# A change to a kernel

A Trainium2 kernel in Tile for eight cores. Each change is traced through the code before it is run; then its result is given, and at the end why.

## The reference

~~~python
import numpy as np
import jax
import jax.numpy as jnp
def _softmax(x, axis=-1):
    return jax.nn.softmax(x, axis=axis)
def _gelu(x):
    return jax.nn.gelu(x, approximate=True)
def _silu(x):
    return jax.nn.silu(x)
def _sigmoid(x):
    return jax.nn.sigmoid(x)
def _layernorm(x, axis=-1, eps=1e-05):
    m = jnp.mean(x, axis=axis, keepdims=True)
    v = jnp.var(x, axis=axis, keepdims=True)
    return (x - m) / jnp.sqrt(v + eps)
def _scatter_add(tgt, idx, src, axis=0):
    return tgt.at[idx].add(src)
def _segment_sum(src, seg, n):
    return jax.ops.segment_sum(src, seg, n)
kernel_name = 'mk_prb_d1_jaxref_r4_9d6eb3'
def setup_float32(seed: int=0):
    np.random.seed(seed)
    _w = jnp.asarray
    def _L0_attn_setup():
        import jax, jax.numpy as jnp
        import numpy as np
        N_HEAD = 16
        MA_K = 0.02
        LEAKY_SLOPE = 0.02
        NEG_INF = -1000000000.0
        def _heads(t, H):
            B, T, C = t.shape
            return t.reshape(B, T, H, C // H).transpose(0, 2, 1, 3)
        key = jax.random.key(0)
        k1, k2, k3, k4 = jax.random.split(key, 4)
        B, T, C = (2, 512, 256)
        x = jax.random.normal(k1, (B, T, C), dtype=jnp.float32)
        s = 1.0 / np.sqrt(C)
        W_attn = jax.random.normal(k2, (C, 2 * C), dtype=jnp.float32) * s
        W_k2 = jax.random.normal(k3, (C, C), dtype=jnp.float32) * s
        W_proj = jax.random.normal(k4, (C, C), dtype=jnp.float32) * s
        return {'x': x, 'W_attn': W_attn, 'W_k2': W_k2, 'W_proj': W_proj}
    _L0_attn_in = _L0_attn_setup()
    def _L0_ffn_setup():
        import jax, jax.numpy as jnp
        import numpy as np
        DIM = 256
        def _reference_tuple_inner(x, W_r, W_k, W_v, mu_r, mu_k):
            B, T, C = x.shape
            x_prev = jnp.concatenate([jnp.zeros((B, 1, C), x.dtype), x[:, :-1, :]], axis=1)
            xr = mu_r * x + (1.0 - mu_r) * x_prev
            xk = mu_k * x + (1.0 - mu_k) * x_prev
            r = jax.nn.sigmoid(jnp.einsum('btc,dc->btd', xr, W_r))
            k = jnp.einsum('btc,dc->btd', xk, W_k)
            k_act = jnp.square(jax.nn.relu(k))
            out = r * jnp.einsum('btc,dc->btd', k_act, W_v)
            new_state = x[:, -1, :]
            return (out, new_state)
        key = jax.random.key(0)
        ks = jax.random.split(key, 6)
        B, T, C = (8, 512, DIM)
        x = jax.random.normal(ks[0], (B, T, C), dtype=jnp.float32)
        s = 1.0 / np.sqrt(C)
        W_r = jax.random.uniform(ks[1], (C, C), jnp.float32, -s, s)
        W_k = jax.random.uniform(ks[2], (C, C), jnp.float32, -s, s)
        W_v = jax.random.uniform(ks[3], (C, C), jnp.float32, -s, s)
        mu_r = jax.random.uniform(ks[4], (C,), jnp.float32)
        mu_k = jax.random.uniform(ks[5], (C,), jnp.float32)
        return {'x': x, 'W_r': W_r, 'W_k': W_k, 'W_v': W_v, 'mu_r': mu_r, 'mu_k': mu_k}
    _L0_ffn_in = _L0_ffn_setup()
    _d = {'L0_attn_x': _L0_attn_in['x'], 'L0_attn_W_attn': _L0_attn_in['W_attn'], 'L0_attn_W_k2': _L0_attn_in['W_k2'], 'L0_attn_W_proj': _L0_attn_in['W_proj'], 'L0_ffn_W_r': _L0_ffn_in['W_r'], 'L0_ffn_W_k': _L0_ffn_in['W_k'], 'L0_ffn_W_v': _L0_ffn_in['W_v'], 'L0_ffn_mu_r': _L0_ffn_in['mu_r'], 'L0_ffn_mu_k': _L0_ffn_in['mu_k']}
    _x0 = _d['L0_attn_x']
    _d['L0_attn_x'] = jax.random.normal(jax.random.fold_in(jax.random.key(0), 1), (4, 2048, 256), dtype=_x0.dtype)
    del _x0
    return _d
def reference_float32(L0_attn_x, L0_attn_W_attn, L0_attn_W_k2, L0_attn_W_proj, L0_ffn_W_r, L0_ffn_W_k, L0_ffn_W_v, L0_ffn_mu_r, L0_ffn_mu_k):
    def _L0_attn_ref(x, W_attn, W_k2, W_proj):
        import jax, jax.numpy as jnp
        import numpy as np
        N_HEAD = 16
        MA_K = 0.02
        LEAKY_SLOPE = 0.02
        NEG_INF = -1000000000.0
        def _heads(t, H):
            B, T, C = t.shape
            return t.reshape(B, T, H, C // H).transpose(0, 2, 1, 3)
        B, T, C = x.shape
        H = N_HEAD
        d = C // H
        scale = 1.0 / jnp.sqrt(jnp.asarray(d, x.dtype))
        qk = x @ W_attn
        q, k = jnp.split(qk, 2, axis=-1)
        q = _heads(q, H)
        k = _heads(k, H)
        v = _heads(x, H)
        scores = jnp.einsum('bhtd,bhsd->bhts', q, k) * scale
        causal = jnp.tril(jnp.ones((T, T), dtype=bool))
        scores = jnp.where(causal, scores, NEG_INF)
        attn = jax.nn.softmax(scores, axis=-1)
        y = jnp.einsum('bhts,bhsd->bhtd', attn, v)
        e = v[:, :, 1:, :] - y[:, :, :-1, :]
        k2 = _heads(x[:, :-1, :] @ W_k2, H)
        q2 = q[:, :, 1:, :]
        qa = -jax.nn.leaky_relu(-q2 * scale, negative_slope=LEAKY_SLOPE)
        ka = jax.nn.sigmoid(MA_K * (k2 * scale))
        w = jnp.einsum('bhtd,bhsd->bhts', qa, ka)
        w = jnp.tril(w)
        y2 = jnp.einsum('bhts,bhsd->bhtd', w, e)
        y2 = jnp.concatenate([jnp.zeros_like(y2[:, :, :1, :]), y2], axis=2)
        def merge(t):
            return t.transpose(0, 2, 1, 3).reshape(B, T, C)
        return merge(y) @ W_proj + merge(y2) @ W_proj
    def _L0_ffn_ref(x, W_r, W_k, W_v, mu_r, mu_k):
        import jax, jax.numpy as jnp
        import numpy as np
        DIM = 256
        def _reference_tuple_inner(x, W_r, W_k, W_v, mu_r, mu_k):
            B, T, C = x.shape
            x_prev = jnp.concatenate([jnp.zeros((B, 1, C), x.dtype), x[:, :-1, :]], axis=1)
            xr = mu_r * x + (1.0 - mu_r) * x_prev
            xk = mu_k * x + (1.0 - mu_k) * x_prev
            r = jax.nn.sigmoid(jnp.einsum('btc,dc->btd', xr, W_r))
            k = jnp.einsum('btc,dc->btd', xk, W_k)
            k_act = jnp.square(jax.nn.relu(k))
            out = r * jnp.einsum('btc,dc->btd', k_act, W_v)
            new_state = x[:, -1, :]
            return (out, new_state)
        return _reference_tuple_inner(x, W_r, W_k, W_v, mu_r, mu_k)[0]
    x = L0_attn_x
    xn = _layernorm(x, axis=-1)
    x = x + _L0_attn_ref(xn, L0_attn_W_attn, L0_attn_W_k2, L0_attn_W_proj) + _L0_ffn_ref(xn, L0_ffn_W_r, L0_ffn_W_k, L0_ffn_W_v, L0_ffn_mu_r, L0_ffn_mu_k)
    return x
_drawn_inputs = setup_float32
def setup_float32(seed=0):
    import zlib
    import numpy as np
    out = dict(_drawn_inputs(seed))
    spreads = {}
    factors = {'L0_attn_W_k2': 64.0,
     'L0_ffn_W_r': 8.0,
     'L0_ffn_W_k': 8.0,
     'L0_ffn_W_v': 8.0,
     'L0_ffn_mu_r': 8.0,
     'L0_ffn_mu_k': 8.0,
     'L0_attn_W_attn': 8.0,
     'L0_attn_W_proj': 6.532}
    for name, (base, spread) in spreads.items():
        noise = np.random.default_rng([zlib.crc32(name.encode()), seed]).standard_normal(out[name].shape)
        drawn = base * np.exp(spread * noise) if base else spread * noise
        out[name] = jnp.asarray(drawn.astype(out[name].dtype))
    for name, factor in factors.items():
        out[name] = (out[name] * factor).astype(out[name].dtype)
    return out
def setup_inputs():
    return {k: jnp.asarray(v).astype(jnp.bfloat16) for k, v in setup_float32(0).items()}
def reference(**inputs):
    out = reference_float32(**{k: v.astype(jnp.float32) for k, v in inputs.items()})
    return jax.tree.map(lambda v: v.astype(jnp.bfloat16), out)
~~~

## The kernel

This version passes the check below.

~~~python
import collections
import contextlib
import ml_dtypes
import numpy as np
from concourse import mybir
import concourse.bass as bass
from concourse.kernels.custom_comms.mesh import tile_mesh_allgather_device, tile_mesh_alltoall_device
AF = mybir.ActivationFunctionType
ALU = mybir.AluOpType
AX = mybir.AxisListType
BF = mybir.dt.bfloat16
F32 = mybir.dt.float32
RG = [list(range(8))]
NEG = -1.0e30
class Ring:
    def __init__(self, n=3):
        self.n, self.i, self.free, self.pend = n, 0, [0.0] * n, []
    def take(self):
        s = self.i % self.n
        self.i += 1
        self.pend.append(s)
        return s
    def at(self, d=0):
        return self.free[(self.i + d) % self.n]
    def done(self, t):
        for s in self.pend:
            self.free[s] = t
        self.pend = []
class Lane:
    def __init__(self):
        self.q = collections.deque()
        self.ready = 0.0
def input_shard_spec():
    return {}
def kernel(tc, ins, outs):
    nc = tc.nc
    x = ins["L0_attn_x"]
    Wa, Wk2, Wp = ins["L0_attn_W_attn"], ins["L0_attn_W_k2"], ins["L0_attn_W_proj"]
    Wr, Wk, Wv = ins["L0_ffn_W_r"], ins["L0_ffn_W_k"], ins["L0_ffn_W_v"]
    mur, muk = ins["L0_ffn_mu_r"], ins["L0_ffn_mu_k"]
    out = outs[0]
    pid = nc.partition_id()
    b = pid // 2
    hf = pid % 2
    edge = np.ones((8, 16), np.float32)
    edge[0, 0:4] = 0.0
    edge_t = nc.inline_tensor(edge)
    bf = ml_dtypes.bfloat16
    r = np.arange(128)
    ident_t = nc.inline_tensor(np.eye(128, dtype=np.float32).astype(bf))
    pos = 64 * np.arange(2)[None, :, None] + (r % 64)[:, None, None]
    mlo_n = np.where(r[None, None, :] > pos, NEG, 0.0)
    mhi_n = np.where(r[None, None, :] < pos, NEG, 0.0)
    i64_n = ((r % 64)[:, None] == np.arange(64)[None, :]).astype(np.float32)
    mask_t = nc.inline_tensor(np.concatenate([mlo_n.reshape(128, 256), mhi_n.reshape(128, 256), i64_n], axis=1).astype(np.float32).astype(bf))
    kb_n = (r % 32 == 16).astype(np.float32)[:, None]
    sm_n = np.broadcast_to((r // 32)[:, None, None, None] == np.arange(4)[None, None, :, None], (128, 2, 4, 16)).reshape(128, 128)
    cf_t = nc.inline_tensor(np.concatenate([kb_n, sm_n.astype(np.float32)], axis=1).astype(np.float32))
    es = contextlib.ExitStack()
    with es:
        cst = es.enter_context(tc.sbuf_pool(name="cst", bufs=1))
        wk = es.enter_context(tc.sbuf_pool(name="wk", bufs=2))
        ptp = es.enter_context(tc.sbuf_pool(name="ptp", bufs=5))
        ps_m = es.enter_context(tc.psum_pool(name="ps_m", bufs=2))
        ps_e = es.enter_context(tc.psum_pool(name="ps_e", bufs=3))
        ps_v = es.enter_context(tc.psum_pool(name="ps_v", bufs=1))
        ring = Ring()
        def misc(shape, dt=F32):
            ring.take()
            return ps_e.tile(shape, dt, name="pe")
        xall = cst.tile([128, 4, 4, 256], BF, name="xall")
        xa = [xall[:, k] for k in range(4)]
        xv = [cst.tile([128, 4, 128], BF, name=f"xv{k}") for k in range(4)]
        wq_s = cst.tile([128, 2, 128], BF, name="wq_s")
        wk_s = cst.tile([128, 2, 128], BF, name="wk_s")
        wk2_s = cst.tile([128, 2, 128], BF, name="wk2_s")
        wp = cst.tile([128, 2, 256], BF, name="wp")
        def ld_x(k, eng):
            src = x[bass.ds(b, 1), 512 * k:512 * (k + 1), :].rearrange("o (i p) c -> p (o i) c", p=128)
            eng.dma_start(out=xa[k], in_=src)
        ident = cst.tile([128, 128], BF, name="ident")
        msk = cst.tile([128, 576], BF, name="msk")
        cf = cst.tile([128, 129], F32, name="cf")
        ld_x(0, nc.sync)
        nc.sync.dma_start(out=ident[:], in_=ident_t[:, :])
        nc.sync.dma_start(out=cf[:], in_=cf_t[:, :])
        nc.scalar.dma_start(out=wk_s[:], in_=Wa[:, bass.ds(hf * 128 + 256, 128)].rearrange("(c p) n -> p c n", p=128))
        nc.scalar.dma_start(out=wq_s[:], in_=Wa[:, bass.ds(hf * 128, 128)].rearrange("(c p) n -> p c n", p=128))
        nc.scalar.dma_start(out=msk[:], in_=mask_t[:, :])
        nc.scalar.dma_start(out=wk2_s[:], in_=Wk2[:, bass.ds(hf * 128, 128)].rearrange("(c p) n -> p c n", p=128))
        for k in range(4):
            if k:
                ld_x(k, nc.sync)
            src = x[bass.ds(b, 1), 512 * k:512 * (k + 1), bass.ds(hf * 128, 128)].rearrange("o (i p) c -> p (o i) c", p=128)
            nc.sync.dma_start(out=xv[k][:], in_=src)
        nc.sync.dma_start(out=wp[:], in_=Wp[:, :].rearrange("(c p) n -> p c n", p=128))
        wf_s = {}
        for nm, W in (("r", Wr), ("k", Wk), ("v", Wv)):
            t = cst.tile([128, 2, 256], BF, name=f"wf_s{nm}")
            nc.sync.dma_start(out=t[:], in_=W[:, :].rearrange("(c p) n -> p c n", p=128))
            wf_s[nm] = t
        mu_s = cst.tile([128, 2, 2], BF, name="mu_s")
        with nc.allow_non_contiguous_dma(reason="small"):
            nc.sync.dma_start(out=mu_s[:, 0, :], in_=mur[:].rearrange("(c p) -> p c", p=128))
            nc.sync.dma_start(out=mu_s[:, 1, :], in_=muk[:].rearrange("(c p) -> p c", p=128))
        xo = cst.tile([128, 4, 2, 256], BF, name="xo")
        for bb in range(4):
            src = x[bb, :, :].rearrange("(k t) d -> t k d", t=512)[bass.ds(pid * 64, 64), :, :]
            nc.sync.dma_start(out=xo[64 * (bb % 2):64 * (bb % 2) + 64, :, bb // 2, :], in_=src)
        xp = cst.tile([16, 256], BF, name="xp")
        nc.sync.dma_start(out=xp[0:4, :], in_=x[:, bass.ds((pid * 64 + 2047) % 2048, 1), :].rearrange("b o d -> (b o) d"))
        for k in range(1, 4):
            nc.sync.dma_start(out=xp[4 * k:4 * k + 4, :], in_=x[:, bass.ds(pid * 64 + (512 * k - 1), 1), :].rearrange("b o d -> (b o) d"))
        edge_s = cst.tile([16, 1], F32, name="edge_s")
        with nc.allow_non_contiguous_dma(reason="small"):
            nc.sync.dma_start(out=edge_s[:], in_=edge_t[bass.ds(pid, 1), :].rearrange("o p -> p o"))
        i64 = msk[:, 512:576]
        def mlo(x, q):
            return msk[64 * x:64 * x + 64, 128 * q:128 * q + 128]
        def mhi(x, q):
            return msk[64 * x:64 * x + 64, 256 + 128 * q:384 + 128 * q]
        kbias = cf[:, 0:1]
        smask = cf[:, 1:129]
        pads = {}
        for name in ("wkp", "wqp", "wk2p"):
            pads[name] = cst.tile([128, 2, 8, 32], BF, name=name)
            nc.vector.memset(pads[name][:], 0.0)
        wqp, wkp, wk2p = pads["wqp"], pads["wkp"], pads["wk2p"]
        def padw(dst, src):
            nc.vector.tensor_copy(dst[:, :, :, 0:16], src[:].rearrange("p c (h d) -> p c h d", d=16))
        mpad = cst.tile([128, 2, 4, 256], BF, name="mpad")
        nc.vector.memset(mpad[:], 0.0)
        phalf = cst.tile([128, 16], F32, name="phalf")
        nc.vector.memset(phalf[:], -0.5)
        vaug = [cst.tile([128, 4 * 8 * 17 + 32 - 17], BF, name=f"vaug{k}") for k in range(4)]
        for k in range(4):
            nc.gpsimd.memset(vaug[k][:, 16:544:17], 1.0)
            nc.gpsimd.memset(vaug[k][:, 544:], 0.0)
        vsh = cst.tile([128, 16, 128], BF, name="vsh")
        nc.gpsimd.memset(vsh[:, 15, :], 0.0)
        sbd = cst.tile([128, 4, 128], BF, name="sbd")
        qbd = [cst.tile([128, 4, 512], BF, name=f"qbd{G}") for G in range(2)]
        qbm = [cst.tile([128, 2, 512], BF, name=f"qbm{G}") for G in range(2)]
        for t in qbm:
            nc.vector.memset(t[:], 0.0)
        wqz = cst.tile([128, 2, 2, 8, 32], BF, name="wqz")
        ebt = [cst.tile([128, 128], BF, name=f"eb{i}") for i in range(2)]
        def late_memsets():
            for G in range(2):
                nc.gpsimd.memset(qbd[G][:], 0.0)
        def stats(src, n, parts, name):
            st = wk.tile([parts, n, 6], F32, name=name + "st")
            mv = cst.tile([parts, n, 2], F32, name=name + "mv")
            rs = cst.tile([parts, n], F32, name=name + "rs")
            def part(lo, hi):
                for i in range(lo, hi):
                    nc.vector.bn_stats(st[:, i, :], src[:, i, :])
                for i in range(lo, hi):
                    nc.vector.bn_aggr(mv[:, i, :], st[:, i, :])
            def fin():
                nc.vector.tensor_scalar(rs[:], mv[:, :, 1], 1e-5, None, op0=ALU.add)
                nc.gpsimd.tensor_tensor(rs[:], rs[:], phalf[0:parts, 0:n], op=ALU.pow)
            return mv, rs, part, fin
        xnT = [cst.tile([128, 2, 512], BF, name=f"xnT{k}") for k in range(4)]
        qT = [[cst.tile([128, 512], BF, name=f"qT{G}_{k}") for k in range(4)] for G in range(2)]
        qa = [[cst.tile([128, 512], BF, name=f"qa{G}_{k}") for k in range(4)] for G in range(2)]
        kT = [[cst.tile([128, 512], BF, name=f"kT{G}_{k}") for k in range(4)] for G in range(2)]
        kaT = [[cst.tile([128, 512], BF, name=f"kaT{G}_{k}") for k in range(4)] for G in range(2)]
        kat = [cst.tile([128, 4, 256], BF, name=f"kat{k}") for k in range(4)]
        vc = cst.tile([128, 16, 128], BF, name="vc")
        def prologue(k):
            mv, rs, part, fin = stats(xa[k], 4, 128, f"ln{k}")
            for i in (0, 2):
                part(i, i + 2)
                if k:
                    yield 0, 0, 850, 0
            fin()
            if k:
                yield 0, 0, 100, 1500
            if k == 0:
                padw(wkp, wk_s)
                padw(wqp, wq_s)
            xn = wk.tile([128, 4, 256], BF, name="xn")
            for i in range(4):
                nc.vector.tensor_scalar(xn[:, i, :], xa[k][:, i, :], mv[:, i, 0:1], rs[:, i:i + 1], op0=ALU.subtract, op1=ALU.mult)
                if k and i % 2 == 1:
                    yield 0, 0, 520, 0
            for i in range(4):
                nc.gpsimd.tensor_scalar(vc[:, 4 * k + i, :], xv[k][:, i, :], mv[:, i, 0:1], rs[:, i:i + 1], op0=ALU.subtract, op1=ALU.mult)
            nc.gpsimd.tensor_copy(vaug[k][:, 0:544].rearrange("p (i h d) -> p i h d", i=4, h=8)[:, :, :, 0:16], vc[:, 4 * k:4 * k + 4, :].rearrange("p i (h d) -> p i h d", d=16))
            yield
            for c in range(2):
                tp = misc([128, 512], BF)
                for i in range(4):
                    nc.tensor.transpose(tp[:, 128 * i:128 * i + 128], xn[:, i, 128 * c:128 * c + 128], ident[:])
                if k == 0 and c == 0:
                    nc.vector.tensor_copy(xnT[k][:, c, :], tp[:])
                else:
                    nc.scalar.copy(xnT[k][:, c, :], tp[:])
                yield
            def proj(w, G):
                pq = misc([128, 512], F32)
                for c in range(2):
                    nc.tensor.matmul(pq[:], w[:, c, 4 * G:4 * G + 4, :].rearrange("p h d -> p (h d)"), xnT[k][:, c, :], start=(c == 0), stop=(c == 1))
                return pq
            for G in range(2):
                pk = proj(wkp, G)
                nc.scalar.activation(kT[G][k][:], pk[:], AF.Identity, bias=kbias)
                yield
                pq = proj(wqp, G)
                if k == 0:
                    nc.vector.tensor_copy(qT[G][k][:], pq[:])
                else:
                    nc.scalar.copy(qT[G][k][:], pq[:])
                nc.scalar.activation(qa[G][k][:], pq[:], AF.Relu, scale=-0.245)
                ql = wk.tile([128, 512], BF, name="ql")
                nc.gpsimd.tensor_scalar(ql[:], qT[G][k][:], -0.005, 0.0, op0=ALU.mult, op1=ALU.add)
                nc.gpsimd.tensor_tensor(qa[G][k][:], qa[G][k][:], ql[:], op=ALU.add)
                yield
        def prologue2(k):
            for G in range(2):
                pk = misc([128, 512], F32)
                for c in range(2):
                    nc.tensor.matmul(pk[:], wk2p[:, c, 4 * G:4 * G + 4, :].rearrange("p h d -> p (h d)"), xnT[k][:, c, :], start=(c == 0), stop=(c == 1))
                nc.scalar.activation(kaT[G][k][:], pk[:], AF.Tanh, scale=0.0025)
                nc.gpsimd.tensor_scalar(kaT[G][k][:], kaT[G][k][:], 0.5, 0.5, op0=ALU.mult, op1=ALU.add)
                yield
            for i2 in range(2):
                pk = misc([128, 2, 256], F32)
                for ii in range(2):
                    i = 2 * i2 + ii
                    for c in range(2):
                        nc.tensor.matmul(pk[:, ii, :], xnT[k][:, c, 128 * i:128 * i + 128], wk2p[:, c, :, :].rearrange("p h d -> p (h d)"), start=(c == 0), stop=(c == 1))
                nc.scalar.activation(kat[k][:, 2 * i2:2 * i2 + 2, :], pk[:], AF.Tanh, scale=0.0025)
                nc.gpsimd.tensor_scalar(kat[k][:, 2 * i2:2 * i2 + 2, :], kat[k][:, 2 * i2:2 * i2 + 2, :], 0.5, 0.5, op0=ALU.mult, op1=ALU.add)
                yield
        ysb = [cst.tile([128, 4, 128], BF, name=f"ysb{k}") for k in range(4)]
        qbmd = set()
        def fill_qbm(k, G):
            if (k, G) in qbmd:
                return
            qbmd.add((k, G))
            eng = nc.vector if k == 0 else nc.gpsimd
            for g in range(4):
                eng.tensor_copy(qbm[G][32 * g:32 * g + 32, g % 2, :], qT[G][k][32 * g:32 * g + 32, :])
        def mdst(base):
            ap = bass.AP(tensor=base.tensor, offset=base.offset + 16, ap=[list(base.ap[0]), [64, 2], [160, 2]])
            return ap
        def max_items(a, n, G):
            items = []
            for i in range(a, a + n):
                k, ii = i // 4, i % 4
                L = 128 * (i + 1)
                nch = (L + 511) // 512
                mpt = wk.tile([128, 4, 4], F32, name="mpt", bufs=4)
                for c in range(nch):
                    w = min(512, L - 512 * c)
                    hs = [(0, 1, 2, 3)] if w <= 256 else [(0, 2), (1, 3)]
                    for gs in hs:
                        last = c == nch - 1
                        def pe(k=k, ii=ii, c=c, w=w, gs=gs, last=last):
                            pm = ps_m.tile([128, len(gs), 1024 // len(gs)], F32, name="pm")
                            half = len(gs) // 2
                            order = [(x * half + y, gs[x * half + y]) for y in range(half) for x in range(2)]
                            for n2, g in order:
                                rs = slice(64 * (g // 2), 64 * (g // 2) + 64)
                                nc.tensor.matmul(pm[:, n2, 0:w], qbm[G][rs, g % 2, 128 * ii:128 * ii + 128], kT[G][c][rs, 0:w], start=(n2 % half == 0), stop=True, skip_group_check=True)
                            if last:
                                for q in range(2):
                                    for n2, g in order:
                                        o = w - 128 + 64 * q
                                        nc.tensor.matmul(pm[:, n2, o:o + 64], mhi(g // 2, q), i64[64 * (g // 2):64 * (g // 2) + 64, :], start=False, stop=True, skip_group_check=True)
                            return pm
                        def dve(pm, i=i, c=c, w=w, gs=gs, mpt=mpt, nch=nch, last=last):
                            nc.vector.tensor_reduce(mpt[:, gs[0]:gs[-1] + 1:gs[1] - gs[0], c], pm[:, :, 0:w], axis=AX.X, op=ALU.max)
                            if last and gs[-1] == 3:
                                base = mpad[:, G, i % 4, :]
                                nc.vector.tensor_reduce(mdst(base), mpt[:, :, 0:nch].rearrange("p (x z) c -> p x z c", z=2), axis=AX.X, op=ALU.max, negate=True)
                        items.append((gs, pe, dve, 85 + 1.042 * w * len(gs), (len(gs) // 2) * (w + 128 * last)))
            return items
        def qaug(a, n, G):
            k, o = a // 4, 128 * (a % 4)
            qg = wk.tile([128, 2, 512], BF, name="qg", bufs=3)
            for z in range(2):
                pq = misc([128, 128 * n], F32)
                for c in range(2):
                    nc.tensor.matmul(pq[:], wqz[:, c, z, 4 * G:4 * G + 4, :].rearrange("p h d -> p (h d)"), xnT[k][:, c, o:o + 128 * n], start=(c == 0), stop=True, skip_group_check=c > 0)
                for ii in range(n):
                    nc.tensor.matmul(pq[:, 128 * ii:128 * ii + 128], mpad[:, G, (a + ii) % 4, 128 * z:128 * z + 128], ident[:], start=False, stop=True, skip_group_check=True)
                nc.scalar.copy(qg[:, z, 0:128 * n], pq[:])
            return qg
        pvb = ps_v.tile([128, 4, 4, 32], F32, name="pv")
        npv = [0]
        class ExpUnit:
            def __init__(self, a, n, G):
                self.a, self.n, self.G = a, n, G
                self.pv = None
                self.qg = None
                self.first = True
                segs = [(j, 0, n) for j in range(a)] + [(a + d, d, n - d) for d in range(n)]
                if n == 4:
                    segs[-2], segs[-1] = segs[-1], segs[-2]
                self.items = []
                cur, w = [], 0
                for (j, d, m) in segs:
                    if w + m > 4:
                        self.items.append(cur)
                        cur, w = [], 0
                    cur.append((j, d, m, w))
                    w += m
                self.items.append(cur)
                self.todo = [(st, gp) for st in range(len(self.items)) for gp in range(2)]
                self.left = len(self.todo)
                self.pts = {}
            def width(self, st):
                return 128 * sum(m for _, _, m, _ in self.items[st])
            def pick(self, gp):
                st = self.todo[0][0]
                for it in self.todo[0:2]:
                    if it[0] == st and it[1] != gp:
                        self.todo.remove(it)
                        return it
                return self.todo.pop(0)
            def kw(self, j, g):
                return kT[self.G][j // 4][64 * (g // 2):64 * (g // 2) + 64, 128 * (j % 4):128 * (j % 4) + 128]
            def pe(self, st, gp, inter):
                gs = (gp, gp + 2)
                out = []
                for g in gs:
                    ring.take()
                    out.append(ps_e.tile([128, 512], F32, name="pe"))
                mms = [(p, g, n, x) for p, g in zip(out, gs) for n, x in enumerate(self.items[st])]
                if inter:
                    mms.sort(key=lambda y: y[2])
                for p, g, n, (j, d, m, w) in mms:
                    q = self.qg[64 * (g // 2):64 * (g // 2) + 64, g % 2, :]
                    nc.tensor.matmul(p[:, 128 * w:128 * (w + m)], self.kw(j, g), q[:, 128 * d:128 * (d + m)], start=(n == 0), stop=True, skip_group_check=n > 0)
                for (j, d, m, w) in self.items[st]:
                    if j >= self.a:
                        for q in range(2):
                            for p, g in zip(out, gs):
                                o = 128 * w + 64 * q
                                nc.tensor.matmul(p[:, o:o + 64], mlo(g // 2, q), i64[64 * (g // 2):64 * (g // 2) + 64, :], start=False, stop=True, skip_group_check=True)
                return out
            def act(self, st, gp, ps):
                if st not in self.pts:
                    self.pts[st] = ptp.tile([128, 4, 512], BF, name="pt")
                w = self.width(st)
                for g2 in range(2):
                    nc.scalar.activation(self.pts[st][:, gp + 2 * g2, 0:w], ps[g2][:, 0:w], AF.Exp, scale=0.25)
            def pvmm(self, st, gp):
                a, n, G, pt = self.a, self.n, self.G, self.pts[st]
                if self.pv is None:
                    if n == 4 or npv[0] + n > 4:
                        npv[0] = 0
                    self.pv = pvb[:, npv[0]:npv[0] + n]
                    npv[0] += n
                for g in (gp, gp + 2):
                    for (j, d, m, w) in self.items[st]:
                        for ii in range(d, d + m):
                            o = 128 * (w + ii - d)
                            c = 17 * (8 * (j % 4) + 4 * G + g)
                            nc.tensor.matmul(self.pv[:, ii, g, :], pt[:, g, o:o + 128], vaug[j // 4][:, c:c + 32], start=self.first, stop=True, skip_group_check=True)
                            self.first = False
                self.left -= 1
                if self.left == 0:
                    k, o = a // 4, a % 4
                    rl = wk.tile([128, 4, 4, 1], F32, name="rl")
                    nc.vector.reciprocal(rl[:, 0:n], self.pv[:, :, :, 16:17])
                    nc.vector.tensor_tensor(ysb[k][:, o:o + n, 64 * G:64 * G + 64].rearrange("p i (g d) -> p i g d", d=16), self.pv[:, :, :, 0:16], rl[:, 0:n].to_broadcast([128, n, 4, 16]), op=ALU.mult)
                    return True
                return False
        sacc = [cst.tile([128, 128], F32, name=f"sacc{i}") for i in range(2)]
        zT = [cst.tile([128, 512], BF, name=f"zT{k}") for k in range(4)]
        ztok = [cst.tile([128, 4, 128], BF, name=f"ztok{z}") for z in range(2)]
        linw = {}
        def fill_qbd(k):
            for G in range(2):
                for g in range(4):
                    nc.gpsimd.tensor_copy(qbd[G][32 * g:32 * g + 32, g, :], qa[G][k][32 * g:32 * g + 32, :])
        def lin_w():
            while "v" not in done:
                yield 0, 0, 0, 1000
            for i in range(16):
                k, ii = i // 4, i % 4
                while ("p2", k) not in done or i > nz[0] + 2:
                    yield 0, 0, 0, 500
                if ii == 0:
                    fill_qbd(k)
                    yield 0, 0, 0, 4500
                wts = []
                for G in range(2):
                    pw = misc([128, 4, 128], F32)
                    nc.tensor.matmul(pw[:], kaT[G][k][:, 128 * ii:128 * ii + 128], qbd[G][:, :, 128 * ii:128 * ii + 128], start=True, stop=True)
                    wt = wk.tile([128, 4, 128], BF, name="wt", bufs=6)
                    nc.scalar.copy(wt[:], pw[:])
                    nc.gpsimd.affine_select(out=wt[:], in_=wt[:], compare_op=ALU.is_ge, fill=0.0, base=-1, pattern=[[0, 4], [1, 128]], channel_multiplier=-1)
                    wts.append(wt)
                    if G == 1:
                        linw[i] = wts
                    yield 260, 478, 0, 0
        nz = [0]
        def lin(i):
            k, ii = i // 4, i % 4
            while i not in linw:
                yield 0, 0, 0, 300
            eb = ebt[i % 2]
            nc.gpsimd.tensor_tensor(eb[:], ysb[k][:, ii, :], vsh[:, i, :], op=ALU.subtract)
            yield 0, 0, 0, 600
            if i < 15:
                pst = misc([128, 2, 64], F32)
                for G in range(2):
                    nc.tensor.matmul(pst[:, G, :], kat[k][:, ii, 128 * G:128 * G + 128], eb[:, 64 * G:64 * G + 64], start=(G == 0), stop=True, skip_group_check=True)
                sa = sacc[i % 2]
                if i == 0:
                    nc.scalar.copy(sa[:], pst[:].rearrange("p g d -> p (g d)"))
                else:
                    sd = wk.tile([128, 128], F32, name="sd")
                    nc.scalar.copy(sd[:], pst[:].rearrange("p g d -> p (g d)"))
                    nc.gpsimd.tensor_tensor(sa[:], sd[:], sacc[(i - 1) % 2][:], op=ALU.add)
                nc.gpsimd.tensor_tensor(sbd[:, i % 4, :], sa[:], smask, op=ALU.mult)
                yield 120, 160, 0, 0
            lin_z(i)
            nz[0] = i + 1
            yield 450, 160, 0, 500
            if i % 4 == 3:
                tp = misc([128, 512], BF)
                for i2 in range(4):
                    nc.tensor.transpose(tp[:, 128 * i2:128 * i2 + 128], ztok[k % 2][:, i2, :], ident[:])
                nc.scalar.copy(zT[k][:], tp[:])
                fin = Lane()
                fin.q.append(task(finish(k), ("fin", k)))
                lanes.insert(0, fin)
                yield 300, 478, 0, 0
        def lin_z(i):
            k, ii = i // 4, i % 4
            eb, wts = ebt[i % 2], linw[i]
            pz = misc([128, 128], F32)
            nc.tensor.matmul(pz[:], ident[:], ysb[k][:, ii, :], start=True, stop=True)
            if i > 0:
                for G in range(2):
                    nc.tensor.matmul(pz[:, 64 * G:64 * G + 64], qa[G][k][:, 128 * ii:128 * ii + 128], sbd[:, (i - 1) % 4, 64 * G:64 * G + 64], start=False, stop=True, skip_group_check=True)
            for h in range(8):
                nc.tensor.matmul(pz[:, 16 * h:16 * h + 16], wts[h // 4][:, h % 4, :], eb[:, 16 * h:16 * h + 16], start=False, stop=True, skip_group_check=True)
            nc.scalar.copy(ztok[k % 2][:, ii, :], pz[:])
        R = cst.tile([128, 8, 256], F32, name="R")
        def ffn():
            mu_f = cst.tile([128, 2, 2], F32, name="mu_f")
            mu1 = cst.tile([128, 2, 2], F32, name="mu1")
            nc.vector.tensor_copy(mu_f[:], mu_s[:])
            nc.vector.tensor_scalar(mu1[:], mu_f[:], -1.0, 1.0, op0=ALU.mult, op1=ALU.add)
            wT = {}
            for nm in ("r", "k", "v"):
                tp = misc([128, 2, 256], BF)
                for c in range(2):
                    for dd in range(2):
                        nc.tensor.transpose(tp[:, c, 128 * dd:128 * dd + 128], wf_s[nm][:, dd, 128 * c:128 * c + 128], ident[:])
                if nm == "v":
                    t = cst.tile([128, 2, 256], BF, name="wvT")
                    nc.scalar.mul(t[:], tp[:], 0.5)
                    wT["v"] = t
                else:
                    z = 0 if nm == "r" else 1
                    a = cst.tile([128, 2, 2, 256], BF, name=f"w{nm}T")
                    for c in range(2):
                        nc.scalar.activation(a[:, 0, c, :], tp[:, c, :], AF.Copy, scale=mu_f[:, z, c:c + 1])
                        nc.scalar.activation(a[:, 1, c, :], tp[:, c, :], AF.Copy, scale=mu1[:, z, c:c + 1])
                    wT[nm] = a
                yield
            xof = xo[:].rearrange("p k q d -> p (k q) d")
            mv, rs, part, fin = stats(xof, 8, 128, "lnf")
            mvp, rsp, partp, finp = stats(xp[:].unsqueeze(1), 1, 16, "lnp")
            partp(0, 1)
            finp()
            yield 0, 0, 500, 0
            for i in range(0, 8, 2):
                part(i, i + 2)
                yield 0, 0, 850, 0
            fin()
            nc.gpsimd.tensor_tensor(rsp[:], rsp[:], edge_s[:], op=ALU.mult)
            yield 0, 0, 100, 2000
            xof_n = cst.tile([128, 8, 256], BF, name="xof_n")
            for i in range(8):
                nc.vector.tensor_scalar(xof_n[:, i, :], xof[:, i, :], mv[:, i, 0:1], rs[:, i:i + 1], op0=ALU.subtract, op1=ALU.mult)
                if i % 2:
                    yield 0, 0, 520, 0
            xp_n = cst.tile([16, 256], BF, name="xp_n")
            nc.vector.tensor_scalar(xp_n[:], xp[:], mvp[:, 0, 0:1], rsp[:, 0:1], op0=ALU.subtract, op1=ALU.mult)
            xT = cst.tile([128, 2, 16, 64], BF, name="xT")
            xpT = cst.tile([128, 2, 16, 64], BF, name="xpT")
            for c in range(2):
                for q in range(2):
                    tp = misc([128, 8, 64], BF)
                    for i in range(4):
                        nc.tensor.transpose(tp[:, 2 * i:2 * i + 2, :].rearrange("p a b -> p (a b)"), xof_n[:, 4 * q + i, 128 * c:128 * c + 128], ident[:])
                    nc.scalar.copy(xT[:, c, 8 * q:8 * q + 8, :], tp[:])
                    yield
                tp = misc([128, 16], BF)
                nc.tensor.transpose(tp[:], xp_n[:, 128 * c:128 * c + 128], ident[0:16, 0:16])
                nc.vector.tensor_copy(xpT[:, c, :, 0], tp[:])
                nc.gpsimd.tensor_copy(xpT[:, c, :, 1:64], xT[:, c, :, 0:63])
            xs = [xT, xpT]
            kact = cst.tile([128, 2, 1024], BF, name="kact")
            for dd in range(2):
                for q in range(2):
                    pk = misc([128, 8, 64], F32)
                    n = 0
                    for s in range(2):
                        for c in range(2):
                            nc.tensor.matmul(pk[:], wT["k"][:, s, c, 128 * dd:128 * dd + 128], xs[s][:, c, 8 * q:8 * q + 8, :], start=(n == 0), stop=(n == 3))
                            n += 1
                    rk = wk.tile([128, 512], BF, name="rk")
                    nc.scalar.activation(rk[:], pk[:].rearrange("p a b -> p (a b)"), AF.Relu)
                    nc.gpsimd.tensor_tensor(kact[:, dd, 512 * q:512 * q + 512], rk[:], rk[:], op=ALU.mult)
                    yield
            for i2 in range(4):
                pr = misc([128, 2, 256], F32)
                for ii in range(2):
                    i = 2 * i2 + ii
                    n = 0
                    for s in range(2):
                        for c in range(2):
                            nc.tensor.matmul(pr[:, ii, :], xs[s][:, c, 2 * i:2 * i + 2, :].rearrange("p a b -> p (a b)"), wT["r"][:, s, c, :], start=(n == 0), stop=(n == 3))
                            n += 1
                th = wk.tile([128, 2, 256], F32, name="th", bufs=1)
                nc.scalar.activation(th[:], pr[:], AF.Tanh, scale=0.5)
                yield
                pf = misc([128, 2, 256], F32)
                for ii in range(2):
                    i = 2 * i2 + ii
                    for e in range(2):
                        nc.tensor.matmul(pf[:, ii, :], kact[:, e, 128 * i:128 * i + 128], wT["v"][:, e, :], start=(e == 0), stop=(e == 1))
                nc.vector.scalar_tensor_tensor(R[:, 2 * i2:2 * i2 + 2, :], th[:], 1.0, pf[:], op0=ALU.add, op1=ALU.mult)
                nc.gpsimd.tensor_tensor(R[:, 2 * i2:2 * i2 + 2, :], R[:, 2 * i2:2 * i2 + 2, :], xof[:, 2 * i2:2 * i2 + 2, :], op=ALU.add)
                yield
        zr = [cst.tile([128, 8, 64], BF, name=f"zr{k}") for k in range(4)]
        osb = [cst.tile([128, 2, 256], BF, name=f"osb{k}") for k in range(4)]
        every = [xall[:].rearrange("p k i c -> p (k i c)").rearrange("p (r f) -> p r f", r=8)] * 4
        def finish(k):
            yield 0, 0, 0, 300
            tile_mesh_alltoall_device(tc, zr[k][:], zT[k][:].rearrange("p (s t) -> p s t", s=8), replica_groups=RG)
            yield 0, 0, 0, 9000
            while "ffn" not in done:
                yield 0, 0, 0, 2000
            for q in range(2):
                po = misc([128, 256], F32)
                for b2 in range(2):
                    for h in range(2):
                        nc.tensor.matmul(po[64 * b2:64 * b2 + 64, :], zr[k][:, 4 * q + 2 * b2 + h, :], wp[:, h, :], start=(h == 0), stop=(h == 1))
                nc.vector.tensor_tensor(osb[k][:, q, :], po[:], R[:, 2 * k + q, :], op=ALU.add)
                yield 500, 0, 350, 0
            yield 0, 0, 0, 500
            tile_mesh_allgather_device(tc, every[k], osb[k][:].rearrange("p q d -> p (q d)"), "R p f -> S p R f", replica_groups=RG)
            yield 0, 0, 0, 9000
            for bb in range(4):
                q, b2 = bb // 2, bb % 2
                nc.sync.dma_start(
                    out=out[bb, 512 * k:512 * k + 512, :].rearrange("(r t) d -> t r d", t=64),
                    in_=every[k][64 * b2:64 * b2 + 64, :, 256 * q:256 * q + 256],
                )
        units = [(a, 2, G) for a in (0, 2, 4, 6) for G in range(2)] + [(8, 4, 0), (8, 4, 1), (12, 4, 0), (12, 2, 1), (14, 2, 1)]
        done = set()
        pro, linl, ffnl, wl = Lane(), Lane(), Lane(), Lane()
        lanes = [pro, linl, wl, ffnl]
        def task(gen, tag):
            for c in gen:
                yield c
            done.add(tag)
        def with_wqz():
            nc.vector.memset(wqz[:], 0.0)
            for z in range(2):
                nc.vector.tensor_copy(wqz[:, :, z, z:8:2, 0:16], wq_s[:].rearrange("p c (h d) -> p c h d", d=16)[:, :, z:8:2, :])
        def vshift():
            nc.gpsimd.dma_start(out=vsh[0:127, :, :], in_=vc[1:128, :, :])
            nc.gpsimd.dma_start(out=vsh[127:128, 0:15, :], in_=vc[0:1, 1:16, :])
            padw(wk2p, wk2_s)
            late_memsets()
            yield 0, 0, 150, 0
        SEM = 190.0
        GHZ = 1.95
        class M:
            pe = act = dve = 0.0
            rg = [0.0] * 4
            row = False
            pm = [0.0, 0.0]
            pmi = 0
        m = M()
        def row_mm(g, cols, wait):
            t = max(m.pe, m.rg[g], wait)
            if not m.row:
                t = max(t, max(m.rg)) + 109
                m.row = True
            m.pe = t
            m.rg[g] = t + cols / GHZ
            return m.rg[g]
        def full_mm(dur, wait):
            t = max(m.pe, max(m.rg), wait) + (109 if m.row else 0)
            m.row = False
            m.pe = t + dur
            m.rg = [m.pe] * 4
            return m.pe
        def step(lane):
            while lane.q:
                w = ring.at()
                try:
                    c = next(lane.q[0])
                except StopIteration:
                    lane.q.popleft()
                    continue
                if c is None:
                    c = (430, 478, 0, 0)
                pe, act, dve, dly = c
                if pe:
                    e = full_mm(pe, w + SEM)
                else:
                    e = m.pe
                fin = e + SEM
                if act:
                    m.act = max(m.act, e + SEM) + act
                    fin = m.act
                if dve:
                    m.dve = max(m.dve, e + SEM) + dve
                    fin = max(fin, m.dve)
                ring.done(fin)
                lane.ready = fin + SEM + dly if pe or act or dve else max(lane.ready, e) + dly
                return True
            return False
        done.add(("p", 0))
        turns = 0
        with tc.manual_schedule(engines={mybir.EngineType.PE, mybir.EngineType.Activation, mybir.EngineType.DVE}):
            for _ in prologue(0):
                pass
            ring.done(0.0)
            for k in range(1, 4):
                pro.q.append(task(prologue(k), ("p", k)))
            pro.q.append(task(vshift(), "v"))
            for k in range(4):
                pro.q.append(task(prologue2(k), ("p2", k)))
            ffnl.q.append(task(ffn(), "ffn"))
            wl.q.append(task(lin_w(), "w"))
            with_wqz()
            ui = 0
            maxq = collections.deque()
            all_units = [ExpUnit(a, n, G) for a, n, G in units]
            expq = collections.deque(all_units)
            slot_user = {}
            pvfree = 0.0
            maxdone = {}
            cur = None
            pvq = collections.deque()
            while True:
                lanes = [l for l in lanes if l.q or l is linl]
                if not (ui < len(units) or maxq or expq or cur or pvq or any(l.q for l in lanes)):
                    break
                if not maxq and ui < len(units) and all(u is None or u.qg is not None for u in (slot_user.get((units[ui][2], i % 4)) for i in range(units[ui][0], units[ui][0] + units[ui][1]))):
                    a, n, G = units[ui]
                    for i in range(a, a + n):
                        slot_user[(G, i % 4)] = all_units[ui]
                    if a % 4 == 0 and G == 0 and a > 0:
                        while ("p", a // 4) not in done:
                            step(pro)
                    fill_qbm(a // 4, G)
                    its = max_items(a, n, G)
                    if ui + 1 < len(units) and ("p", units[ui + 1][0] // 4) in done:
                        fill_qbm(units[ui + 1][0] // 4, units[ui + 1][2])
                    for z, it in enumerate(its):
                        maxq.append((it, (a, G) if z == len(its) - 1 else None))
                    ui += 1
                if cur is None and expq and expq[0].qg is not None:
                    cur = expq.popleft()
                cand = []
                turns += 1
                assert turns < 5000
                now = m.pe
                if maxq:
                    w = max(now, m.pm[m.pmi] + SEM)
                    if not m.row:
                        w = max(w, max(m.rg)) + 109
                    cand.append((w - now - 0.5 * max(0.0, now + 1300 - m.dve), "max"))
                if cur is not None:
                    w = max(now, ring.at(0) + SEM, ring.at(1) + SEM - 250, cur.rdy)
                    if not m.row:
                        w = max(w, max(m.rg)) + 109
                    cand.append((w - now - 0.5 * max(0.0, now + 1300 - m.act) - 0, "exp"))
                for u in ([] if cur is None else []) + list(expq)[0:1]:
                    r = maxdone.get((u.a, u.G))
                    if u.qg is None and r is not None:
                        w = max(now, max(m.rg), ring.at(0) + SEM, r) + (109 if m.row else 0)
                        cand.append((w - now - 500, "qaug"))
                if pvq:
                    w = max(now, max(m.rg), pvq[0][0], pvfree if pvq[0][1].pv is None else 0.0) + (109 if m.row else 0)
                    np_ = len(pvq)
                    cand.append((w - now + 300 - 150 * np_ - (2000 if np_ >= 7 else 0), "pv"))
                for z, l in enumerate(lanes):
                    if not l.q:
                        continue
                    w = max(now, max(m.rg), ring.at(0) + SEM, l.ready) + (109 if m.row else 0)
                    age = max(0.0, now - l.ready)
                    back = (200 - 0 if l is pro else 200) - (0.12 if l is ffnl else 0.5) * age
                    cand.append((w - now + back, z))
                cost, what = min(cand, key=lambda c: c[0])
                if what == "max":
                    it, tag = maxq.popleft()
                    pm = it[1]()
                    e = max(row_mm(x, it[4], m.pm[m.pmi] + SEM) for x in range(2))
                    it[2](pm)
                    m.dve = max(m.dve, e + SEM) + it[3]
                    m.pm[m.pmi] = m.dve
                    m.pmi ^= 1
                    if tag:
                        maxdone[tag] = m.dve + 300
                elif what == "exp":
                    st, gp = cur.pick(None)
                    f = [ring.at(0), ring.at(1)]
                    ps = cur.pe(st, gp, f[1] + SEM <= max(m.pe, f[0] + SEM) + 140)
                    w = cur.width(st)
                    sl = list(ring.pend)
                    ring.pend = []
                    for z in range(2):
                        e = row_mm(z, w + (130 if st * 4 >= cur.a else 0), f[z] + SEM)
                        m.act = max(m.act, e + SEM) + 51 + 0.833 * w
                        ring.free[sl[z]] = m.act
                    cur.act(st, gp, ps)
                    pvq.append((m.act + SEM, cur, (st, gp)))
                    if not cur.todo:
                        cur = None
                elif what == "qaug":
                    u = expq[0]
                    w = ring.at()
                    u.qg = qaug(u.a, u.n, u.G)
                    e = full_mm(390 * u.n, w + SEM)
                    m.act = max(m.act, e + SEM) + 102 + 214 * u.n
                    ring.done(m.act)
                    u.rdy = m.act + SEM
                elif what == "pv":
                    for _ in range(2):
                        if not pvq or pvq[0][0] > m.pe + 300 or (pvq[0][1].pv is None and pvfree > m.pe):
                            if _:
                                break
                        r, u, it = pvq.popleft()
                        full_mm(27 * 2 * sum(x[2] for x in u.items[it[0]]), r)
                        if u.pvmm(*it):
                            m.dve = max(m.dve, m.pe + SEM) + 500
                            pvfree = m.dve + SEM
                            if u.G == 1:
                                for i in range(u.a, u.a + u.n):
                                    linl.q.append(task(lin(i), ("lin", i)))
                                linl.ready = max(linl.ready, m.dve + SEM)
                else:
                    step(lanes[what])
~~~

## The check

Each version is built for the chip and then run in the instruction-level simulator with its race detector on. The run must end, and the outputs must be finite and agree with the reference within bounds. A version can fail by a data race, a semaphore race, a deadlock, NaN or inf, wrong values, a read of memory that it has not written, or a refusal by the build. The simulator fills memory that was never written with NaN and refuses most reads of bytes that still belong to an earlier tile. Tile gives a tile its slot at its first write; tiles of one tag take their slots in the order in which the code first writes them, while other ready work may be reordered; a deadlock over slots is found when the kernel is built. The race detector takes semaphore waits and drains, with what follows from them, as order. Queue order serves between TensorE's matmuls and transposes, except in the row-tile case below; on another engine it does not order a compute instruction's write after an earlier compute instruction's read, whatever the distance. It also counts as data races, when nothing orders them, two engines on one PSUM bank and 32-partition quadrant, reads included; two matmuls from different row tiles of one tiling mode into one bank and quadrant; and two Pool instructions in which different Q7 cores both read or both write the same 16 partitions, the cores being counted from each operand's start partition. A wait on an engine's compute instruction covers its earlier compute instructions. Most reads of SBUF or PSUM bytes last written under another tensor's name are refused, padding included.

## Change 1, to the kernel above

~~~diff
--- before.py
+++ after.py
@@ -696,7 +696,12 @@
                         continue
                     w = max(now, max(m.rg), ring.at(0) + SEM, l.ready) + (109 if m.row else 0)
                     age = max(0.0, now - l.ready)
-                    back = (200 - 0 if l is pro else 200) - (0.12 if l is ffnl else 0.5) * age
+                    back = 200 - (0.12 if l is ffnl else 0.5) * age
+                    kn = (units[ui - 1][0] if ui else 0) // 4 + 1
+                    if l is pro and kn < 4 and ("p", kn) not in done:
+                        back = -200 - 1.0 * age
+                    if l is ffnl and ("p", 1) not in done:
+                        back = 5000
                     cand.append((w - now + back, z))
                 cost, what = min(cand, key=lambda c: c[0])
                 if what == "max":
~~~

### Trace

1. Hunk by hunk (there is one). The emission cost of a lane changes: the constant becomes `back = 200 - ...`, which equals the old value. While block `kn` has not been projected, `pro` gets `back = -200 - 1.0 * age`. While `("p", 1)` is not done, `ffnl` gets `back = 5000`. No buffer, shape, tag or operand changes. Only the order of emission changes, and `tc.manual_schedule` keeps that order on PE, Activation and DVE.

2. Values of `kn`. At `ui = 0`, `0 // 4 + 1 = 1`. For units with a = 0 and 2, `kn` = 1. For a = 4 and 6 it is 2, for a = 8 it is 3, and for a = 12 it is 4, where `kn < 4` closes the branch. `units[ui - 1]` is read only when `ui` is nonzero. `pro.q` holds p1, p2, p3, v, p2_0..3 in order, so each boosted `pro` step starts at a block at or before `kn`.

3. Can a held-back lane hang the build loop? A cost of 5000 is finite, and `min` still takes ffn if it stands alone. `pro` needs nothing from ffn. A boosted step moves `lane.ready` past the step, so `w` rises again. Thirteen steps finish p1, after which ffn costs what it did before. Nothing here approaches 5000 turns.

4. Could a consumer now be emitted before its producer? Units of block k stay behind `while ("p", a // 4) not in done: step(pro)`. `lin_w` waits on `"v"` and `("p2", k)`, `lin` on `linw`, and `finish` on `"ffn"`. Each of these is a test on `done`, independent of cost.

5. The early `fill_qbm` now meets p1 done sooner. While unit (2,2,1) is admitted, the next unit is (4,2,0), so `qbm[0]` is refilled with block 1. Admission requires `not maxq`, so every maximum item of (2,2,0) has already been emitted. The same holds for (8,4,1) to (12,4,0), and for (12,4,0) to (12,2,1), whose last `qbm[1]` user was (8,4,1).

6. Slots. Tag `pe` has three. Each lane step fills and evacuates its tile before its yield, and an exp pair takes two and evacuates both. `wt` has 6, with `i > nz[0] + 2` allowing three pairs. `xn` and `ql` belong to one sequential lane. `th` is used by ffn alone.

7. Tag `pt` has five slots, hence ten half items. Can more `pro` work push `pvq` beyond that? From seven entries the pv cost falls by 2000, to about -2750 plus its wait. Exp would need `m.act` to lag by more than 4 µs to beat that, and the first pv pop is unconditional. A boosted `pro` step takes no `pt`. Overflow looks remote, though only the simulated clock prevents it.

8. `every` is `xall` for all four k. The first allgather overwrites the `xa[k]` inputs. `finish(0)` follows `lin(3)`, which follows `"v"`, which is queued after p3, so all `xa` reads precede it in emission.

9. Does `finish(1)` gather into `xall` before `finish(0)` has emitted its output DMAs? No flag forbids it. `yield 0, 0, 0, 9000` separates gather from DMA, and only lane times separate the two finishes. If ffn ended after both were waiting, both would pass `while "ffn" not in done` within about 2000 ns, and block 0 would be stored from block 1's bytes.

10. Size of that risk: ffn has about 29 steps. It loses only the interval of p1, thirteen steps or roughly 10 to 15 µs. `pro` becomes faster, so `finish(0)` and `finish(1)` move earlier while ffn moves later, both in the dangerous direction. Against it, `finish(1)` needs `lin(4)` to `lin(7)` in one serial lane, several microseconds each, plus its own 9000 ns alltoall delay. The gap closes only if ffn is still running about when `lin(7)` ends. A hand count cannot place that point to within 10 µs.

11. PSUM and cross-engine order: dependencies come from emission order, and Tile generates the semaphores. Score, maximum and mask matmuls keep their row-tile banks within their own functions. No new race source appears.

12. Weighing: dependencies are guarded by `done`, and slots by in-step evacuation and the pv bonus. The riskiest place is the shared `every`, held apart only by the 9000 delays and by ffn being ready in time. If it failed, block 0 would come out finite and wrong. The more likely forecast is a pass.

Verdict before the run: it passes the check (chance of passing: 69 in 100).

### Result

The version gave wrong values.

~~~text
AssertionError: relative error 5.101023e-01 > 2e-2
assert 0.5101023398781742 < 0.02
~~~

## Trying a fix

Step 9 found this fault. The relative error 5.101023e-01 against 2e-2 likely is block 0 stored from block 1's gather: holding ffn back with `back = 5000` lets both finishes wait for it. A repair must order each gather after the previous block's output DMAs; separate buffers would cost SBUF.

~~~diff
--- before.py
+++ after.py
@@ -551,4 +551,6 @@
                 yield 500, 0, 350, 0
             yield 0, 0, 0, 500
+            while k > 0 and ("fin", k - 1) not in done:
+                yield 0, 0, 0, 500
             tile_mesh_allgather_device(tc, every[k], osb[k][:].rearrange("p q d -> p (q d)"), "R p f -> S p R f", replica_groups=RG)
             yield 0, 0, 0, 9000
~~~

The tag `("fin", k - 1)` enters `done` only after all four output DMAs of that block are emitted, so the next gather becomes a later write that Tile orders after their reads. The predecessor never waits on its successor, so no cycle arises. About eighteen extra turns per 9000 delay stay far below 5000. All cores emit the same order. The remaining risk is a second ordering fault that the wrong values hid. Chance of passing: 88 in 100.

The patched version passed the check.

The pass bears out step 9: with each gather emitted after the previous block's stores, the values agree. It does not show which blocks met, so the try's pair 0 and 1, and the wait on ffn as its trigger, stay guesses. The patch cures the fault and keeps change 1 whole. What it rules out is a gather emitted before the earlier block's stores, an order that one shared buffer cannot bear in general. The patched version was not run on a chip.

## Why change 1 failed

The rule comes from the code together with Tile's tracking: dependencies follow emission order. Gather, gather, store, store on one buffer is therefore fully synchronised, which gives finite wrong values and no race. Before the change only the modelled lane times kept another `finish` lane out of the gap at `yield 0, 0, 0, 9000`, and that yield reserves nothing. A chip would be harmed too: the emitted program itself stores the wrong block (not run).

The trace in hindsight. Step 9 found the place and the right consequence: "No flag forbids it." Step 10 then turned to a time estimate, which it admitted a hand count could not settle, and step 12 forecast a pass all the same. The estimate rested on "It loses only the interval of p1", which is false. The boost `if l is pro and kn < 4 and ("p", kn) not in done` also favours `pro` over `ffnl` for blocks 2 and 3, while the age of `ffnl` counts only 0.12.

Step 10 also weighed only blocks 0 and 1, though the same gap exists between any two `finish` lanes. Its sentence "The gap closes only if ffn is still running about when `lin(7)` ends" is therefore too strong. Step 12 treated the 9000 delays as holding the blocks apart, but `l.ready` enters a lane's cost only through a `max` and its age, and `min` may still take any lane. The 9000 between gather and stores is itself the window in which another lane can gather. Step 4's "Each of these is a test on `done`" is also loose, since `lin` tests `linw`, but that did no harm.

The printed code showed a shared buffer filled and drained across a yield, with nothing in `done` guarding it, under a change that edits exactly the order of lanes. Step 7's `pt` worry was no fault here: the run ended, and the patched version, with the same tag and cost formulas, passed.

To carry over. When a change alters the emission order of interleaved generators, look for a shared buffer that is written before a yield and read after it; unless a flag, one serial lane or another test in the code keeps other writers out, a modelled delay does not protect it, and Tile will faithfully synchronise the wrong order.
